# A change to a kernel

A Trainium2 kernel in raw Bass. Each change is traced through the code before it is run; then its result is given, and at the end why.

## The inputs

From the reference program:

~~~python
kernel_name = 'mk_vit_tower_cls_d1_tok_img1024_r4_aed929'
~~~

The reference program's inputs, by name, type and shape:

~~~text
x: float32 [32, 3, 96, 96]
cls_tok: float32 [1, 1, 256]
L0_tok_w: float32 [256, 768]
L0_tok_b: float32 [256]
L0_tok_cls_token: float32 [256]
L0_tok_pos: float32 [37, 256]
L0_attn_mask: int32 [2, 512]
L0_attn_Wq: float32 [256, 256]
L0_attn_Wk: float32 [256, 256]
L0_attn_Wv: float32 [256, 256]
L0_attn_gq: float32 [16]
L0_attn_bq: float32 [16]
L0_attn_gk: float32 [16]
L0_attn_bk: float32 [16]
L0_attn_Wo: float32 [256, 256]
L0_attn_bo: float32 [256]
L0_ffn_ln_gamma: float32 [256]
L0_ffn_ln_beta: float32 [256]
L0_ffn_abel_w: float32 [256, 256]
L0_ffn_abel_b: float32 [256]
L0_ffn_moe_gate_w: float32 [256, 8]
L0_ffn_moe_gate_b: float32 [8]
L0_ffn_ew1: float32 [8, 256, 512]
L0_ffn_eb1: float32 [8, 512]
L0_ffn_ew2: float32 [8, 512, 256]
L0_ffn_eb2: float32 [8, 256]
L0_ffn_gens: float32 [3, 256, 256]
L0_ffn_gc_w: float32 [512, 1]
L0_ffn_gc_b: float32 [1]
~~~

## The kernel

This version passes the check below. Parts that the changes do not touch are left out, as marked.

~~~python
from contextlib import ExitStack
import concourse.bass as bass
import numpy as np
from concourse import mybir
B, SEQ, D = 32, 38, 256
IPT = 3
T = IPT * SEQ
NT = -(-B // IPT)
TLAST = B * SEQ - (NT - 1) * T
FK = 6
NH, HD = 16, 16
VW = HD + 1
E, HID = 8, 512
NS = (2 * B * SEQ + E * 127) // 128
PW = D + E
EPS = 1e-5
NEG = -1e30
G = 3
# ... lines 19 to 32 stand in the diff
    ctx = ExitStack()
    with ctx:
        def sb(name, width, dt=fp32):
            return ctx.enter_context(nc.sbuf_tensor(name, [128, width], dt))
        def sem(name):
            return ctx.enter_context(nc.semaphore(name))
        xs_dram = nc.dram_tensor("xs_rows", (NS * 128, D), fp32, kind="Internal").ap()
        ys_dram = nc.dram_tensor("ys_rows", (NS * 128, D), fp32, kind="Internal").ap()
        patch_sb = sb("patch_sb", 4 * FK * T)
        wtok_sb = sb("wtok_sb", FK * D)
        wqkv_sb = sb("wqkv_sb", 2 * 3 * D)
# ... lines 44 to 49 stand in the diff
        con_sb = sb("con_sb", NCONST)
        idb_sb = sb("idb_sb", T, bf16)
        maskb_sb = sb("maskb_sb", T, bf16)
        h_sb = sb("h_sb", NT * D)
        hb_sb = sb("hb_sb", NT * D)
        h1_sb = sb("h1_sb", NT * D)
        qk_sb = sb("qk_sb", NT * 2 * D)
        v_sb = sb("v_sb", NT * NH * VW)
        stage_sb = sb("stage_sb", 2 * D)
# ... lines 59 to 65 stand in the diff
        attT_sb = sb("attT_sb", 2 * T)
        mv_sb = sb("mv_sb", 2 * NT)
        mv2_sb = sb("mv2_sb", 2 * NT)
        ss_sb = sb("ss_sb", NT * 2 * NH)
        half_sb = sb("half_sb", 1)
        r1_sb = sb("r1_sb", NT)
        rr_sb = sb("rr_sb", 6 * NT)
        mx_sb = sb("mx_sb", NH)
        rc_sb = sb("rc_sb", NH)
# ... lines 75 to 83 left out
            return t_[0:T, ds(k * w, w)]
        b2_sb = p_sb[:, 0:E * D]
        y_sb = p_sb[:, E * D:E * D + G * 512]
        yT_sb = wtok_sb
        b1_sb = qk_sb[:, 0:E * HID]
# ... lines 89 to 99 stand in the diff
        YT = [yT_sb[:, n * 512:(n + 1) * 512] for n in range(G)]
        hid_sb, hidT_sb = sq_sb, stage_sb
        zero_sb = h1_sb[:, 0:NS * D // 4]
        rt_sb = sq_sb[:, 0:8 * E * NT]
        cmp_sb = pT_sb[:, 0:NS * E]
        wc_sb = pT_sb[:, 256:256 + 4 * NH]
# ... lines 106 to 109 left out
        xs_sb, xsT_sb = qn_sb[:, 0:2 * D], qn_sb[:, 2 * D:4 * D]
        ys_sb = pT_sb
        bank = [ctx.enter_context(nc.psum_tensor(f"bank{n}", [128, 512], fp32)) for n in range(8)]
        d_tok = [sem(f"d_tok{k}") for k in range(FK)]
        d_con, d_qkv, d_w, d_exp = sem("d_con"), sem("d_qkv"), sem("d_w"), sem("d_exp")
        d_patch = [sem(f"d_patch{n}") for n in range(4)]
        d_zero, d_b, d_gen, d_scat = sem("d_zero"), sem("d_b"), sem("d_gen"), sem("d_scat")
        d_xs = [sem("d_xs0"), sem("d_xs1")]
        d_ys_c1 = [sem("d_ys0_c1"), sem("d_ys1_c1")]
        d_gather = [sem(f"d_gather{n}") for n in range(NT)]
        d_out = sem("d_out")
        consts_set, zero_set, half_set = sem("consts_set"), sem("zero_set"), sem("half_set")
        dve_chain, pool_chain = sem("dve_chain"), sem("pool_chain")
        embedded, h_added_cr = sem("embedded"), sem("h_added_cr")
        stats1, rstd1, hb_set = sem("stats1"), sem("rstd1"), sem("hb_set")
        w_centred, xh_set, xh_turned, xT_set_cr = sem("w_centred"), sem("xh_set"), sem("xh_turned"), sem("xT_set_cr")
        qk_made, v_made, qk_squared_cr, v_kept_cr, ss_set_cr = (
# ... lines 127 to 132 stand in the diff
        h1_stats, rstd2 = sem("h1_stats"), sem("rstd2")
        zs_set, z_turned, zT_set_cr, pre_made, pre_kept_cr = (
            sem("zs_set"), sem("z_turned"), sem("zT_set_cr"), sem("pre_made"), sem("pre_kept_cr"))
        top_set, idx_set, abel_set = sem("top_set"), sem("idx_set"), sem("abel_set")
        onehot_set, ranked, slots_set, experts_set = sem("onehot_set"), sem("ranked"), sem("slots_set"), sem("experts_set")
        gap_set, ratio_set, resid_set, abelw_set = sem("gap_set"), sem("ratio_set"), sem("resid_set"), sem("abelw_set")
        n_part, n_max, n_scaled, v_staged = sem("n_part"), sem("n_max"), sem("n_scaled"), sem("v_staged")
        x_made, x_kept, x_turned, x_evac, p_made, y_set = (
            sem("x_made"), sem("x_kept"), sem("x_turned"), sem("x_evac"), sem("p_made"), sem("y_set"))
        var_set, root_set = sem("var_set"), sem("root_set")
        z_bounded = sem("z_bounded")
        poly_set, stats_done = sem("poly_set"), sem("stats_done")
        s_made, s_kept_cr, s_turned, s_evac = sem("s_made"), sem("s_kept_cr"), sem("s_turned"), sem("s_evac")
        e_made, e_kept, e_turned, e_evac = sem("e_made"), sem("e_kept"), sem("e_turned"), sem("e_evac")
        xs_turned, xsT_set, hid_made, hid_biased_cr, gelu_set = (
            sem("xs_turned"), sem("xsT_set"), sem("hid_made"), sem("hid_biased_cr"), sem("gelu_set"))
        hid_turned_c1, hidT_set_c1, ys_made, ys_set_cr = sem("hid_turned_c1"), sem("hidT_set_c1"), sem("ys_made"), sem("ys_set_cr")
        m1_set, moe_set, moe_turned, moeT_set, rot_made, rot_kept, z_set = (
            sem("m1_set"), sem("moe_set"), sem("moe_turned"), sem("moeT_set"), sem("rot_made"), sem("rot_kept"), sem("z_set"))
        gexp_set, gate_set, diff_set, out_set = sem("gexp_set"), sem("gate_set"), sem("diff_set"), sem("out_set")
        ident = con_sb[:, K_ID:K_ID + 128]
        identT = con_sb[0:T, K_ID:K_ID + T]
        def col(c):
            return col_sb[:, c:c + 1]
        def pairs(eng, step, n):
# ... lines 158 to 183 stand in the diff
        def _(sp):
            sp.sem_inc(d_ys_c1[0], 16)
            sp.sem_inc(d_ys_c1[1], 16)
            sp.dma_start(patch_sb[:, 0:FK * T], patches[0]).then_inc(d_patch[0], 16)
            for k in range(FK):
                sp.dma_start(wtok_sb[:, k * D:(k + 1) * D], w_tok[:, k * D:(k + 1) * D]).then_inc(d_tok[k], 16)
            for t in range(1, 4):
                sp.dma_start(patch_sb[:, t * FK * T:(t + 1) * FK * T], patches[t]).then_inc(d_patch[t], 16)
            sp.dma_start(con_sb[:, :], consts).then_inc(d_con, 16)
            sp.dma_start(wqkv_sb[:, :], w_qkv).then_inc(d_qkv, 16)
            for t in range(4, NT):
                sp.wait_ge(embedded, t - 3)
                s = t % 4
                sp.dma_start(patch_sb[:, s * FK * T:(s + 1) * FK * T], patches[t]).then_inc(d_patch[s], 16)
            sp.dma_start(wo_sb[:, :], w_o).then_inc(d_w, 16)
            sp.dma_start(wpre_sb[:, :], w_pre).then_inc(d_w, 16)
            sp.wait_ge(zero_set, 1)
            zview = xs_dram.rearrange("(p a) d -> p (a d)", p=128)
            ZW = NS * D // 4
# ... lines 203 to 214 stand in the diff
            def store(j, s):
                sp.wait_ge(ys_set_cr, j + 3)
                sp.dma_start(ys_dram[ds(j * 128, 128), :], ys_sb[:, s * D:(s + 1) * D]).then_inc(d_ys_c1[s], 16)
            def slot_step(j, s):
                sp.wait_ge(xs_turned, j + 3)
                load(j + 4, s)
                store(j, s)
            sp.wait_ge(d_scat, 16 * 2 * NT)
            load(0, 0)
            load(1, 1)
            sp.wait_ge(y_set, G)
            sp.dma_start(b1_sb, b1.broadcast_to([128, E * HID])).then_inc(d_b, 16)
            for j in range(2):
                sp.wait_ge(xs_turned, j + 1)
                load(j + 2, j)
            pairs(sp, slot_step, NS - 4)
            for j in range(NS - 4, NS):
                store(j, j % 2)
            def out_tile(t):
                sp.wait_ge(out_set, t + 1)
                sp.dma_start(out[ds(t * T, T), :], h1_sb[0:T, ds(t * D, D)]).then_inc(d_out, 16)
            with sp.Fori(0, NT - 1) as t:
                out_tile(t)
            sp.wait_ge(out_set, NT)
            sp.dma_start(out[(NT - 1) * T:B * SEQ, :], h1_sb[0:TLAST, (NT - 1) * D:NT * D]).then_inc(d_out, 16)
            sp.wait_ge(d_out, 16 * NT)
        @block.gpsimd
        def _(pool):
# ... lines 243 to 251 left out
            def rstd_of(a, b, count):
# ... lines 253 to 255 left out
                pool.tensor_tensor(r1_sb[0:T, a:b], r1_sb[0:T, a:b], half_sb[0:T, :].broadcast_to([T, b - a]),
                                   ALU.pow).then_inc(rstd1, 1)
            rstd_of(0, 8, 8)
            rstd_of(8, NT, NT)
# ... lines 260 to 277 stand in the diff
                m2 = mv2_sb[0:T, 2 * a:2 * b].rearrange("p (t c) -> p t c", c=2)[:, :, 0]
                half = half_sb[0:T, :].broadcast_to([T, b - a])
                R = [rr_sb[0:T, n * NT + a:n * NT + b] for n in range(5)]
                link(pool.tensor_scalar(R[0], v2, EPS, None, ALU.add))
                link(pool.tensor_scalar(R[1], R[0], EPS, None, ALU.mult))
# ... lines 283 to 285 left out
                link(pool.tensor_tensor(R[2], m2, R[1], ALU.mult))
                link(pool.tensor_scalar(R[2], R[2], -1.0, None, ALU.mult))
                link(pool.tensor_tensor(R[3], m2, R[0], ALU.mult))
                link(pool.tensor_scalar(R[3], R[3], -1.0, None, ALU.mult))
# ... lines 290 to 314 left out
        def _(act):
            act.dma_start(row_sb[:, :], rows).then_inc(d_con, 16)
            act.dma_start(col_sb[:, :], cols).then_inc(d_con, 16)
            act.sem_inc(xT_set_cr, 2)
            act.sem_inc(qk_squared_cr, 2)
            act.sem_inc(evac_cr, 2)
            act.sem_inc(zT_set_cr, 2)
            act.sem_inc(hidT_set_c1, 1)
            def keep_xT(t, s):
                act.wait_ge(xh_turned, t + 1)
                nc.scalar.activation(xT_sb[:, s * 2 * T:(s + 1) * 2 * T], bank[s][:, 0:2 * T], ACT.Copy).then_inc(xT_set_cr, 1)
            def qkv_step(t, s, more=True):
# ... lines 327 to 329 left out
                nc.scalar.activation(qk_sb[0:T, ds(t * 2 * D, 2 * D)], bank[4 + s][0:T, :], ACT.Copy)
                act.wait_ge(ss_set_cr, t + 1)
                nc.scalar.activation(sq_sb[0:T, s * 2 * D:(s + 1) * 2 * D], bank[4 + s][0:T, :], ACT.Square).then_inc(qk_squared_cr, 1)
            act.wait_ge(d_con, 48)
            keep_xT(0, 0)
            def root(n):
                a, b = (0, 8 * 2 * NH) if n == 0 else (8 * 2 * NH, NT * 2 * NH)
                act.wait_ge(var_set, n + 1)
                nc.scalar.activation(newton_sb[0:T, a:b], ss_sb[0:T, a:b], ACT.Sqrt).then_inc(root_set, 1)
            pairs(act, qkv_step, 8)
            root(0)
            qkv_step(NT - 3, 0)
# ... lines 342 to 356 stand in the diff
                nc.scalar.activation(p, p, ACT.Exp).then_inc(probs_set, 1)
            def keep_pT(u, b, g):
                act.wait_ge(turned, u + 1)
                nc.scalar.activation(pT_sb[0:T, (g % 2) * 4 * T:(g % 2 + 1) * 4 * T], bank[b][0:T, 0:4 * T], ACT.Copy).then_inc(evac_cr, 1)
            def keep_attT(u, b):
# ... lines 362 to 370 stand in the diff
                    keep_attT(*u["A"])
                keep_pT(*u["P2"], 2)
                keep_pT(*u["P3"], 3)
# ... lines 374 to 381 stand in the diff
            keep_attT(*LAST_USE)
            act.wait_ge(rstd2, 1)
            def stage_z(t, s):
                nc.scalar.activation(stage_sb[0:T, s * D:(s + 1) * D], h1_sb[0:T, ds(t * D, D)], ACT.Identity,
                                     scale=rr_sb[0:T, ds(NT + t, 1)], bias=rr_sb[0:T, ds(2 * NT + t, 1)]).then_inc(zs_set, 1)
            def keep_zT(t, s):
                act.wait_ge(z_turned, t + 1)
                for c in range(2):
                    last = nc.scalar.activation(xT_sb[:, (2 * s + c) * T:(2 * s + c + 1) * T], bank[s][:, c * T:(c + 1) * T],
                                                ACT.Identity, scale=col(C_GAM + c), bias=col(C_BET + c))
# ... lines 392 to 402 left out
            pairs(act, pre_step, NT - 3)
# ... lines 404 to 408 left out
            nc.scalar.activation(h1_sb[0:T, :].rearrange("p (t d) -> p t d", d=D),
                                 v_sb[0:T, 0:NT * PW].rearrange("p (t d) -> p t d", d=PW)[:, :, 0:D], ACT.Gelu).then_inc(abel_set, 1)
            x = 0
            for dst, b0 in ((A2, 5), (A3, 2), (A4, 5)):
                for n in range(G):
                    x += 1
                    act.wait_ge(x_made, x)
                    nc.scalar.activation(dst[n], bank[b0 + n][:, :], ACT.Copy).then_inc(x_kept, 1)
            act.wait_ge(slots_set, 2)
            for n in range(G):
                act.wait_ge(x_turned, n + 1)
                nc.scalar.activation(A4T[n], bank[n % 2][:, :], ACT.Copy).then_inc(x_evac, 1)
            squarings = act.value_load(nrmi_sb[0:1, 2:3], min_val=SQUARINGS, max_val=20)
            with act.Fori(0, squarings) as j:
                for n in range(G):
                    act.wait_ge(s_turned, 3 * j + n + 1)
                    nc.scalar.activation(YT[n], bank[n][:, :], ACT.Copy).then_inc(s_evac, 1)
# ... lines 426 to 435 left out
            def slot_step(j, s, ahead=2):
                act.wait_ge(hid_turned_c1, j + 2)
                nc.scalar.activation(hidT_sb[:, :], bank[0][:, :], ACT.Copy).then_inc(hidT_set_c1, 1)
# ... lines 439 to 448 left out
            for n in range(2):
                act.wait_ge(e_turned, n + 1)
                nc.scalar.activation(YT[n], bank[4 + 2 * n][:, :], ACT.Copy).then_inc(e_evac, 1)
            def weigh(t):
# ... lines 453 to 456 left out
                nc.scalar.activation(sq_sb[0:n, s * D:(s + 1) * D], qk_sb[0:n, t * D:(t + 1) * D], ACT.Copy,
                                     scale=wt_sb[0:n, 2 * NT + t:2 * NT + t + 1]).then_inc(m1_set, 1)
            def keep_moeT(t):
                s = t % 2
                act.wait_ge(moe_turned, t + 1)
                nc.scalar.activation(xT_sb[:, s * 2 * T:(s + 1) * 2 * T], bank[s][:, 0:2 * T], ACT.Copy).then_inc(moeT_set, 1)
            def gate_exp(t):
                n = real(t)
                act.wait_ge(z_bounded, t + 1)
                nc.scalar.activation(z_sb[0:n, 2 * NT + t:2 * NT + t + 1], z_sb[0:n, NT + t:NT + t + 1], ACT.Exp,
                                     scale=-1.0).then_inc(gexp_set, 1)
# ... lines 468 to 475 left out
        def _(dve):
# ... lines 477 to 485 left out
            dve.sem_inc(h1_added_c1, 1)
            dve.wait_ge(d_con, 48)
            nc.vector.memset(z_sb[:, :], 0.0)
            nc.vector.tensor_copy(idb_sb[0:T, :], identT).then_inc(consts_set, 1)
            nc.vector.tensor_copy(maskb_sb[0:T, :], con_sb[0:T, K_MASK:K_MASK + T]).then_inc(consts_set, 1)
            link(nc.vector.tensor_tensor(row_sb[0:T, R_BASE:R_BASE + D], row_sb[0:T, R_BASE:R_BASE + D], row_sb[0:T, R_POS:R_POS + D], ALU.add))
            def stats(src, t):
                nc.vector.bn_stats(stat_sb[0:T, ds(6 * t, 6)], src[0:T, ds(t * D, D)]).then_inc(stats_done, 1)
# ... lines 494 to 505 left out
            def aggregate(dst, a, b, before, done):
                for t in range(a, b):
                    dve.wait_ge(stats_done, before + t + 1)
                    nc.vector.bn_aggr(dst[0:T, 2 * t:2 * t + 2], stat_sb[0:T, 6 * t:6 * t + 6]).then_inc(done, 1)
            aggregate(mv_sb, 0, 8, 0, stats1)
            dve.wait_ge(d_qkv, 16)
            for k in range(2):
# ... lines 513 to 516 left out
                nc.vector.tensor_tensor(w3, w3, m.unsqueeze(2).broadcast_to([128, 2 * NH, HD]), ALU.add).then_inc(w_centred, 1)
# ... lines 518 to 524 left out
            def norm_x(t, s):
                nc.vector.tensor_scalar(stage_sb[0:T, s * D:(s + 1) * D], h_sb[0:T, ds(t * D, D)],
                                        mv_sb[0:T, ds(2 * t, 1)], r1_sb[0:T, ds(t, 1)], ALU.subtract, ALU.mult).then_inc(xh_set, 1)
            def qkv_step(t, s, more=True):
# ... lines 529 to 533 left out
                nc.vector.tensor_copy(v[:, :, 0:HD], bank[2 + s][0:T, 0:D].rearrange("p (h d) -> p h d", d=HD)).then_inc(v_kept_cr, 1)
# ... lines 535 to 538 left out
            def variance(n):
                a, b = (0, 8 * 2 * NH) if n == 0 else (8 * 2 * NH, NT * 2 * NH)
                dve.wait_ge(ss_set_cr, (8 if n == 0 else NT) + 2)
                nc.vector.tensor_scalar(ss_sb[0:T, a:b], ss_sb[0:T, a:b], 1.0 / HD, EPS, ALU.mult, ALU.add).then_inc(var_set, 1)
            def newton(n):
                a, b = (0, 8 * 2 * NH) if n == 0 else (8 * 2 * NH, NT * 2 * NH)
                v, r = ss_sb[0:T, a:b], newton_sb[0:T, a:b]
                u = newton_sb[0:T, NT * 2 * NH + a:NT * 2 * NH + b]
                dve.wait_ge(root_set, n + 1)
                link(nc.vector.reciprocal(r, r))
                link(nc.vector.tensor_tensor(u, r, r, ALU.mult))
                link(nc.vector.tensor_tensor(u, u, v, ALU.mult))
                link(nc.vector.tensor_scalar(u, u, -0.5, 1.5, ALU.mult, ALU.add))
                link(nc.vector.tensor_tensor(v, r, u, ALU.mult))
# ... lines 553 to 555 left out
            pairs(dve, qkv_step, 8)
            variance(0)
            qkv_step(NT - 3, 0)
            newton(0)
            qkv_step(NT - 2, 1, False)
            qkv_step(NT - 1, 0, False)
            variance(1)
# ... lines 563 to 571 stand in the diff
                    for b in range(2):
                        sc = bank[4 + 2 * hf + b][0:T, 0:4 * T].rearrange("p (n m) -> p n m", n=4)
                        h0 = (2 * hf + b) * 4
                        last = nc.vector.tensor_reduce(mx_sb[0:T, h0:h0 + 4], sc, AX.X, ALU.max)
                    last.then_inc(max_set, 1)
                    dve.wait_ge(max_set, 2 * t + hf + 1)
                    for b in range(2):
                        sc = bank[4 + 2 * hf + b][0:T, 0:4 * T].rearrange("p (n m) -> p n m", n=4)
                        h0 = (2 * hf + b) * 4
                        p = p_sb[0:T, (s * NH + h0) * T:(s * NH + h0 + 4) * T].rearrange("p (n m) -> p n m", n=4)
                        last = nc.vector.tensor_tensor(p, sc, mx_sb[0:T, h0:h0 + 4].unsqueeze(2).broadcast_to([T, 4, T]), ALU.subtract)
                    last.then_inc(shifted_cr, 1)
            def add_output(t):
                dve.wait_ge(wo_made, t + 1)
                nc.vector.tensor_tensor(h1_sb[0:T, ds(t * D, D)], bank[3][0:T, 0:D], hb_sb[0:T, ds(t * D, D)],
                                        ALU.add).then_inc(h1_added_c1, 1)
            def attn_step(t, s):
# ... lines 589 to 604 stand in the diff
                dve.wait_ge(rc_set, t + 1)
                nc.vector.tensor_tensor(att_sb[0:T, s * D:(s + 1) * D].rearrange("p (h d) -> p h d", d=HD), pv[:, :, 0:HD],
                                        rc_sb[0:T, :].unsqueeze(2).broadcast_to([T, NH, HD]), ALU.mult).then_inc(att_set_c1, 1)
                if isinstance(t, int) and t == 8:
                    column_sums()
                if isinstance(t, int) and t == 9:
# ... lines 611 to 617 left out
            def scale_generators():
                dve.wait_ge(n_max, 1)
                link(nc.vector.tensor_scalar(nrm_sb[:, 8:9], nrm_sb[:, 7:8], 1.0 / THETA, None, ALU.mult))
# ... lines 621 to 623 left out
                link(nc.vector.tensor_scalar(nrmi_sb[:, 3:4], nrmi_sb[:, 2:3], -1.0, 127.0, ALU.mult, ALU.add))
                link(nc.vector.tensor_scalar(nrm_sb[:, 9:10].bitcast(i32), nrmi_sb[:, 3:4], 23, None, ALU.logical_shift_left))
                link(nc.vector.tensor_scalar(nrm_sb[:, 10:11], nrm_sb[:, 8:9], EXPM_LIMIT / THETA, 3e38, ALU.is_ge, ALU.mult))
                link(nc.vector.tensor_scalar(nrm_sb[:, 10:11], nrm_sb[:, 10:11], 1e10, None, ALU.mult))
                link(nc.vector.tensor_tensor(nrm_sb[:, 11:12], nrm_sb[:, 10:11], nrm_sb[:, 10:11], ALU.subtract))
                link(nc.vector.tensor_tensor(nrm_sb[:, 12:13], nrm_sb[:, 9:10], nrm_sb[:, 11:12], ALU.add))
                for m in (a_sb, aT_sb[:, :]):
# ... lines 631 to 642 stand in the diff
            dve.wait_ge(rstd2, 1)
            def pre_step(t, s):
                h1 = h1_sb[0:T, ds(t * D, D)]
                nc.vector.tensor_scalar(h_sb[0:T, ds(t * D, D)], h1, mv2_sb[0:T, ds(2 * t, 1)], rr_sb[0:T, ds(NT + t, 1)],
                                        ALU.subtract, ALU.mult)
                nc.vector.tensor_scalar(hb_sb[0:T, ds(t * D, D)], h1, rr_sb[0:T, ds(4 * NT + t, 1)], rr_sb[0:T, ds(3 * NT + t, 1)],
                                        ALU.mult, ALU.add)
                dve.wait_ge(pre_made, t + 1)
                nc.vector.tensor_tensor(v_sb[0:T, ds(t * PW, PW)], bank[2 + s][0:T, 0:PW], row_sb[0:T, R_PRE:R_PRE + PW],
                                        ALU.add).then_inc(pre_kept_cr, 1)
            pairs(dve, pre_step, NT - 1)
            pre_step(NT - 1, 0)
            dve.wait_ge(pre_kept_cr, NT + 2)
            for t in range(NT):
                nc.vector.max(top_sb[0:T, t * 8:(t + 1) * 8], v_sb[0:T, t * PW + D:(t + 1) * PW]).then_inc(top_set, 1)
            for t in range(NT):
                dve.wait_ge(top_set, t + 1)
                nc.vector.max_index(idx_sb[0:T, t * 8:(t + 1) * 8], top_sb[0:T, t * 8:(t + 1) * 8],
                                    v_sb[0:T, t * PW + D:(t + 1) * PW]).then_inc(idx_set, 1)
# ... lines 662 to 664 left out
            nc.vector.tensor_tensor(wt_sb[0:T, 0:NT], top3[:, :, 1], top3[:, :, 0], ALU.subtract).then_inc(gap_set, 1)
# ... lines 666 to 704 left out
            nc.vector.tensor_tensor(wt_sb[0:T, 3 * NT:4 * NT], wt_sb[0:T, NT:2 * NT], wt_sb[0:T, 2 * NT:3 * NT],
                                    ALU.mult).then_inc(resid_set, 1)
# ... lines 707 to 742 left out
            with dve.Fori(0, squarings) as j:
                for n in range(G):
                    dve.wait_ge(s_made, 3 * j + n + 1)
                    nc.vector.scalar_tensor_tensor(out=Y[n], in0=Y[n], scalar=2.0, in1=bank[5 + n][:, :],
                                                   op0=ALU.mult, op1=ALU.add).then_inc(s_kept_cr, 1)
# ... lines 748 to 776 left out
            def combine(t):
# ... lines 778 to 781 left out
                nc.vector.scalar_tensor_tensor(out=qn_sb[0:n, s * D:(s + 1) * D], in0=qk_sb[0:n, (NT + t) * D:(NT + t + 1) * D],
                                               scalar=wt_sb[0:n, 3 * NT + t:3 * NT + t + 1], in1=sq_sb[0:n, s * D:(s + 1) * D],
                                               op0=ALU.mult, op1=ALU.add).then_inc(moe_set, 1)
            def rotated(t):
# ... lines 786 to 788 left out
                nc.vector.tensor_tensor(mo, bank[2 + s][0:n, 0:D], qn_sb[0:n, s * D:(s + 1) * D], ALU.add).then_inc(rot_kept, 1)
                dve.wait_ge(rot_kept, t + 1)
                nc.vector.tensor_tensor_reduce(att_sb[0:n, s * D:(s + 1) * D], mo, row_sb[0:n, R_GW + D:R_GW + 2 * D], 1.0,
                                               z_sb[0:n, t:t + 1], ALU.mult, ALU.add, z_sb[0:n, NT + t:NT + t + 1]).then_inc(z_set, 1)
# ... lines 793 to 795 left out
            def result(t):
# ... lines 797 to 799 left out
                nc.vector.tensor_tensor(mo, mo, o, ALU.subtract).then_inc(diff_set, 1)
# ... lines 801 to 804 left out
                nc.vector.scalar_tensor_tensor(out=o, in0=mo, scalar=g, in1=hb_sb[0:n, t * D:(t + 1) * D],
                                               op0=ALU.mult, op1=ALU.add).then_inc(out_set, 1)
# ... lines 807 to 815 left out
        def _(pe):
# ... lines 817 to 833 left out
            def turn_two(dst, src):
                for c in range(2):
                    last = nc.tensor.transpose(dst[:, c * T:(c + 1) * T], src[:, c * 128:(c + 1) * 128], identT)
# ... lines 837 to 854 left out
                last.then_inc(v_made, 1)
            pe.wait_ge(w_centred, 2)
            turn_x(0, 0)
            pairs(pe, qkv_step, NT - 1)
# ... lines 859 to 885 stand in the diff
                for n in range(4):
                    h0 = (s * NH + 4 * g + n) * T
                    last = nc.tensor.transpose(bank[b][0:T, n * T:(n + 1) * T], p_sb[0:T, h0:h0 + T], identT)
                last.then_inc(turned, 1)
            def values(t, s, g, u, b):
                pe.wait_ge(evac_cr, u + 3)
                if g == 0:
# ... lines 893 to 899 stand in the diff
                last.then_inc(pv_made, 1)
            def turn_att(t, s, u, b):
                pe.wait_ge(att_set_c1, t + 2)
                pe.wait_ge(evac_cr, u + 1)
                turn_two(bank[b], att_sb[0:T, s * D:(s + 1) * D]).then_inc(turned, 1)
            def output(t, u, b):
                pe.wait_ge(evac_cr, u + 3)
                pe.wait_ge(h1_added_c1, t + 1)
                for k in range(2):
                    last = nc.tensor.matmul(bank[3][0:T, 0:D], attT_sb[:, k * T:(k + 1) * T], wo_sb[:, k * D:(k + 1) * D],
# ... lines 910 to 920 stand in the diff
                    turn_att(t - 1, 1 - s, *u["A"])
                values(t, s, 0, *u["P0"])
                turn_probs(t, s, 2, *u["P2"])
                values(t, s, 1, *u["P1"])
                if "A" in u:
                    output(t - 1, *u["A"])
# ... lines 927 to 935 stand in the diff
            def turn_z(t, s):
                pe.wait_ge(zs_set, t + 1)
                pe.wait_ge(zT_set_cr, t + 1)
                turn_two(bank[s], stage_sb[0:T, s * D:(s + 1) * D]).then_inc(z_turned, 1)
            def pre_step(t, s, more=True):
# ... lines 941 to 944 left out
                for k in range(2):
                    last = nc.tensor.matmul(bank[2 + s][0:T, 0:PW], xT_sb[:, (2 * s + k) * T:(2 * s + k + 1) * T],
                                            wpre_sb[:, k * PW:(k + 1) * PW], start=(k == 0), stop=(k == 1))
                last.then_inc(pre_made, 1)
            turn_z(0, 0)
            pairs(pe, pre_step, NT - 1)
            pre_step(NT - 1, 0, False)
            def rank():
                pe.wait_ge(onehot_set, 1)
                L = E * NT
                for b, k in ((0, K_LOW), (1, K_ONE)):
                    last = nc.tensor.matmul(bank[b][0:T, 0:L], con_sb[0:T, k:k + T], rt_sb[0:T, 2 * L:3 * L], start=True, stop=True)
                last.then_inc(ranked, 1)
            def product(dst, xT, y):
# ... lines 959 to 970 left out
            for n in range(G):
                product(bank[5 + n], AT[n], A[n]).then_inc(x_made, 1)
# ... lines 973 to 987 left out
            for m in range(2):
                for n in range(G):
                    pe.wait_ge(x_evac, n + 1)
                    pe.wait_ge(poly_set, G * m + n + 1)
                    product(bank[(2, 5)[m] + n], A4T[n], poly[n]).then_inc(p_made, 1)
# ... lines 993 to 1001 left out
            pe.wait_ge(d_exp, 32)
# ... lines 1003 to 1081 left out
def _constants():
    con = np.zeros((128, NCONST), np.float32)
    p = np.arange(128)
    con[:, K_ID:K_ID + 128] = np.eye(128)
    q, m = np.meshgrid(np.arange(T), np.arange(T), indexing="ij")
    con[:T, K_MASK:K_MASK + T] = np.where((q // SEQ == m // SEQ) & (m <= q), 0.0, NEG)
    con[:, K_LOW:K_LOW + 128] = p[:, None] < p[None, :]
    con[:, K_ONE:K_ONE + 128] = 1.0
    con[:, K_IOTA:K_IOTA + 32] = np.arange(32)
    con[TLAST:, K_INV + NT - 1] = 100.0
    con[:, K_SEG:K_SEG + E * NT] = (np.arange(E * NT) % NT != 0)
    return con
def kernel(x, cls_tok, L0_tok_w, L0_tok_b, L0_tok_cls_token, L0_tok_pos, L0_attn_mask, L0_attn_Wq, L0_attn_Wk, L0_attn_Wv,
           L0_attn_gq, L0_attn_bq, L0_attn_gk, L0_attn_bk, L0_attn_Wo, L0_attn_bo, L0_ffn_ln_gamma, L0_ffn_ln_beta,
# ... lines 1096 to 1099 left out
    f32 = np.float32
    P = 16
    x = np.asarray(x)
    C, W = x.shape[1], x.shape[2] // P
    patches = x.reshape(B, C, W, P, W, P).transpose(0, 2, 4, 1, 3, 5).reshape(B, W * W, C * P * P)
    tok = np.zeros((NT * IPT, SEQ, C * P * P), f32)
# ... lines 1106 to 1116 stand in the diff
    for n in range(IPT):
        r = n * SEQ
        rows[r, R_BASE:R_BASE + D] = np.asarray(cls_tok).reshape(D)
        rows[r + 1, R_BASE:R_BASE + D] = L0_tok_cls_token
        rows[r + 2:r + SEQ, R_BASE:R_BASE + D] = L0_tok_b
        rows[r + 1:r + SEQ, R_POS:R_POS + D] = L0_tok_pos
    rows[:, R_BO:R_BO + D] = L0_attn_bo
    rows[:, R_PRE:R_PRE + D] = L0_ffn_abel_b
# ... lines 1125 to 1130 stand in the diff
        "w_tok": _rows_to_partitions(np.asarray(L0_tok_w).T),
        "w_qkv": _rows_to_partitions(np.concatenate([L0_attn_Wq, L0_attn_Wk, L0_attn_Wv]).T),
        "w_o": _rows_to_partitions(np.asarray(L0_attn_Wo).T),
        "w_pre": _rows_to_partitions(np.concatenate([L0_ffn_abel_w, L0_ffn_moe_gate_w], axis=1)),
        "w1": _rows_to_partitions(L0_ffn_ew1),
        "w2": _rows_to_partitions(L0_ffn_ew2),
        "b1": np.asarray(L0_ffn_eb1).reshape(1, E * HID),
        "b2": np.asarray(L0_ffn_eb2).reshape(1, E * D),
        "gens": _rows_to_partitions(gens),
        "gens_t": _rows_to_partitions(gens.transpose(0, 2, 1)),
        "cols": cols, "rows": rows, "consts": _constants(),
    }
    nc = bacc.Bacc("TRN2", target_bir_lowering=False, num_devices=1)
    arrays = {f"in_{k}": np.ascontiguousarray(v) for k, v in arrays.items()}
# ... lines 1145 to 1149 left out
~~~

## The check

Each version is built for the chip and then run in the instruction-level simulator with its race detector on. The run must end, and the outputs must be finite and agree with the reference within bounds. A version can fail by a data race, a semaphore race, a deadlock, NaN or inf, wrong values, a read of memory that it has not written, or a refusal by the build. The simulator fills memory that was never written with NaN and refuses most reads of bytes that still belong to an earlier tile.

## Change 1, to the kernel above

~~~diff
--- before.py
+++ after.py
@@ -19,14 +19,16 @@
 SQUARINGS = 4
 THETA = 1.7
 EXPM_LIMIT = 3.925724783138660 * 2.0 ** 17
-C_GQ, C_BQ, C_GK, C_BK, C_GAM, C_BET, C_EPS = 0, 1, 2, 4, 6, 8, 10
-NCOL = 12
+C_GAM, C_BET = 0, 2
+NCOL = 4
 R_BASE, R_POS, R_BO, R_PRE, R_GW, R_GCB = 0, D, 2 * D, 3 * D, 3 * D + PW, 5 * D + PW
-NROW = 5 * D + PW + 1
-K_ID, K_MASK, K_LOW, K_ONE, K_IOTA, K_INV, K_SEG, K_SEG8 = 0, 128, 256, 384, 512, 544, 566, 654
-NCONST = 664
+R_QK = R_GCB + 1
+NROW = R_QK + 4 * HD
+K_ID, K_MASK, K_LOW, K_ONE, K_IOTA, K_INV, K_SEG = 0, 128, 256, 384, 512, 544, 566
+NCONST = 654
 def vit_kernel(nc, patches, w_tok, w_qkv, w_o, w_pre, w1, w2, b1, b2, gens, gens_t,
                cols, rows, consts, out):
+    f32r = mybir.dt.float32r
     fp32, bf16, i32, u32 = mybir.dt.float32, mybir.dt.bfloat16, mybir.dt.int32, mybir.dt.uint32
     ALU, ACT, AX = mybir.AluOpType, mybir.ActivationFunctionType, mybir.AxisListType
     ds = bass.ds
@@ -44,6 +46,12 @@
         wo_sb = sb("wo_sb", 2 * D)
         wpre_sb = sb("wpre_sb", 2 * PW)
         w1_sb = sb("w1_sb", E * 2 * HID)
+        with ExitStack() as early:
+            def early_sb(name, width, dt):
+                return early.enter_context(nc.sbuf_tensor(name, [128, width], dt))
+            parts_sb = early_sb("parts_sb", 2 * 8 * D, f32r)
+            qkT_sb = early_sb("qkT_sb", 2 * 16 * T, f32r)
+            ident_r = early_sb("ident_r", T, f32r)
         w2_sb = sb("w2_sb", E * 4 * D)
         col_sb = sb("col_sb", NCOL)
         row_sb = sb("row_sb", NROW)
@@ -59,7 +67,7 @@
         xT_sb = sb("xT_sb", 2 * 2 * T)
         sq_sb = sb("sq_sb", 2 * 2 * D)
         qn_sb = sb("qn_sb", 2 * 2 * D)
-        qkT_sb = sb("qkT_sb", 2 * 6 * T)
+        spare_sb = sb("spare_sb", 2 * 512)
         p_sb = sb("p_sb", 2 * NH * T)
         pT_sb = sb("pT_sb", 2 * 4 * T)
         att_sb = sb("att_sb", 2 * D)
@@ -89,11 +97,21 @@
         a_sb, aT_sb = patch_sb[:, 0:G * 512], wqkv_sb
         keep_v_sb = sq_sb[:, 0:2 * NH * VW]
         newton_sb = p_sb[:, 0:2 * NT * 2 * NH]
+        gain_sb, shift_sb = wtok_sb[:, 0:2 * D], wtok_sb[:, 2 * D:4 * D]
+        def parts(s, k, low):
+            at = (2 * s + k) * 4 * D
+            p = parts_sb[0:T, at:at + 4 * D]
+            if k == 0:
+                return p.rearrange("p (h a b d) -> p h a b d", a=2, b=2, d=HD)[:, :, low, :, :]
+            return p.rearrange("p (h a b d) -> p h a b d", a=2, b=2, d=HD)[:, :, :, low, :]
+        def normed(s, k):
+            at = (2 * s + k) * D
+            return qn_sb[0:T, at:at + D].rearrange("p (h d) -> p h d", d=HD).unsqueeze(2).broadcast_to([T, NH, 2, HD])
         A2 = [qk_sb[:, n * 512:(n + 1) * 512] for n in range(G)]
         A3 = [qk_sb[:, (3 + n) * 512:(4 + n) * 512] for n in range(G)]
         A4 = [qk_sb[:, (6 + n) * 512:(7 + n) * 512] for n in range(G)]
-        poly = [qk_sb[:, 9 * 512:10 * 512], qk_sb[:, 10 * 512:11 * 512], qkT_sb[:, 0:512]]
-        A4T = [qkT_sb[:, 512:1024], sq_sb[:, 0:512], sq_sb[:, 512:1024]]
+        poly = [qk_sb[:, 9 * 512:10 * 512], qk_sb[:, 10 * 512:11 * 512], spare_sb[:, 0:512]]
+        A4T = [spare_sb[:, 512:1024], sq_sb[:, 0:512], sq_sb[:, 512:1024]]
         A = [a_sb[:, n * 512:(n + 1) * 512] for n in range(G)]
         AT = [aT_sb[:, n * 512:(n + 1) * 512] for n in range(G)]
         Y = [y_sb[:, n * 512:(n + 1) * 512] for n in range(G)]
@@ -127,6 +145,8 @@
             sem("qk_made"), sem("v_made"), sem("qk_squared_cr"), sem("v_kept_cr"), sem("ss_set_cr"))
         rstd_qk = sem("rstd_qk")
         qn_set, turned, evac_cr = sem("qn_set"), sem("turned"), sem("evac_cr")
+        gains_set, scaled_set, affine_set, high_set, low_set, idr_set = (
+            sem("gains_set"), sem("scaled_set"), sem("affine_set"), sem("high_set"), sem("low_set"), sem("idr_set"))
         scored, shifted_cr, max_set, probs_set = sem("scored"), sem("shifted_cr"), sem("max_set"), sem("probs_set")
         pv_made, rc_set, att_set_c1, wo_made, h1_added_c1 = (
             sem("pv_made"), sem("rc_set"), sem("att_set"), sem("wo_made"), sem("h1_added"))
@@ -158,26 +178,28 @@
             with eng.Fori(0, n // 2) as i:
                 step(2 * i, 0)
                 step(2 * i + 1, 1)
-        def uses(t):
+        QK = ["Q0", "Q1", "K0", "K1"]
+        def names_of(t):
             known = isinstance(t, int)
-            names = ["T"] * (not known or t <= NT - 3) + ["P0", "P1"] + ["A"] * (not known or t > 0) + ["P2", "P3"]
-            if known:
-                first = 2 + sum(len(uses(n)) for n in range(t)) if t else 2
-            else:
-                first = 6 * t + 1
-            return {name: (first + n, (first + n) % 2 if known else (1 + n) % 2) for n, name in enumerate(names)}
-        LAST_USE = (6 * NT - 1, 1)
+            return (QK if not known or t <= NT - 3 else []) + ["P0", "P1"] + (["A"] if not known or t > 0 else []) + ["P2", "P3"]
+        def first_use(t):
+            if isinstance(t, int):
+                return 8 + sum(len(names_of(n)) for n in range(t))
+            return 9 * t + 7
+        def uses(t, s):
+            odd = first_use(t) % 2 if isinstance(t, int) else (s + 1) % 2
+            return {name: (first_use(t) + n, (odd + n) % 2) for n, name in enumerate(names_of(t))}
+        LAST_USE = (first_use(NT), first_use(NT) % 2)
         def real(t):
             return T if t < NT - 1 else TLAST
         def last_tile(t):
             return isinstance(t, int) and t == NT - 1
         def attn_tiles(eng, step):
             step(0, 0)
-            step(1, 1)
-            with eng.Fori(1, 4) as i:
-                step(2 * i, 0)
+            with eng.Fori(0, 3) as i:
                 step(2 * i + 1, 1)
-            for t in range(8, NT):
+                step(2 * i + 2, 0)
+            for t in range(7, NT):
                 step(t, t % 2)
         block = ctx.enter_context(nc.Block())
         @block.sync
@@ -203,12 +225,12 @@
             for n in range(4):
                 sp.dma_start(zview[:, n * ZW:(n + 1) * ZW], zero_sb).then_inc(d_zero, 16)
             sp.dma_start(w1_sb[:, :], w1).then_inc(d_exp, 16)
-            sp.dma_start(w2_sb[:, :], w2).then_inc(d_exp, 16)
             sp.wait_ge(embedded, NT)
             sp.dma_start(a_sb, gens).then_inc(d_gen, 16)
             sp.wait_ge(v_made, NT)
             sp.dma_start(aT_sb[:, :], gens_t).then_inc(d_gen, 16)
             sp.wait_ge(h1_added_c1, NT + 1)
+            sp.dma_start(w2_sb[:, :], w2).then_inc(d_exp, 16)
             sp.dma_start(b2_sb, b2.broadcast_to([128, E * D])).then_inc(d_b, 16)
             def load(j, s):
                 sp.dma_start(xs_sb[:, s * D:(s + 1) * D], xs_dram[ds(j * 128, 128), :]).then_inc(d_xs[s], 16)
@@ -260,18 +282,39 @@
             bo = row_sb[0:T, R_BO:R_BO + D].unsqueeze(1).broadcast_to([T, NT, D])
             pool.tensor_tensor(hb_sb[0:T, :].rearrange("p (t d) -> p t d", d=D),
                                h_sb[0:T, :].rearrange("p (t d) -> p t d", d=D), bo, ALU.add).then_inc(hb_set, 1)
+            for n in range(2):
+                for at, dst in ((R_QK, gain_sb), (R_QK + 2 * HD, shift_sb)):
+                    v = row_sb[0:T, at + n * HD:at + (n + 1) * HD].unsqueeze(1).broadcast_to([T, NH, HD])
+                    pool.tensor_copy(dst[0:T, n * D:(n + 1) * D].rearrange("p (h d) -> p h d", d=HD), v).then_inc(gains_set, 1)
+            pool.wait_ge(gains_set, 4)
+            def affine(t, s):
+                qk = qn_sb[0:T, s * 2 * D:(s + 1) * 2 * D]
+                pool.wait_ge(qn_set, t + 1)
+                pool.tensor_tensor(qk, qk, gain_sb[0:T, :], ALU.mult).then_inc(scaled_set, 1)
+                pool.wait_ge(scaled_set, t + 1)
+                pool.tensor_tensor(qk, qk, shift_sb[0:T, :], ALU.add).then_inc(affine_set, 1)
             def stage_v(t, s):
                 pool.tensor_copy(keep_v_sb[0:T, s * NH * VW:(s + 1) * NH * VW], v_sb[0:T, ds(t * NH * VW, NH * VW)]).then_inc(v_staged, 1)
-            def stage_step(t, s):
+            def pool_step(t, s):
+                if not isinstance(t, int) or t <= NT - 5:
+                    affine(t + 4, s)
                 pool.wait_ge(pv_made, 4 * t + 4)
                 stage_v(t + 2, s)
+            affine(0, 0)
+            affine(1, 1)
             pool.wait_ge(ss_set_cr, NT + 2)
             stage_v(0, 0)
             stage_v(1, 1)
-            pairs(pool, stage_step, 8)
+            affine(2, 0)
+            affine(3, 1)
+            pool_step(0, 0)
+            with pool.Fori(0, 3) as i:
+                pool_step(2 * i + 1, 1)
+                pool_step(2 * i + 2, 0)
+            pool_step(7, 1)
             pool.wait_ge(n_part, 1)
             pool.partition_all_reduce(nrm_sb[:, 7:8], nrm_sb[:, 6:7], 128, bass.bass_isa.ReduceOp.max).then_inc(n_max, 1)
-            stage_step(NT - 3, 0)
+            pool_step(8, 0)
             def rstd_pair(a, b, count):
                 pool.wait_ge(h1_stats, count)
                 v2 = mv2_sb[0:T, 2 * a:2 * b].rearrange("p (t c) -> p t c", c=2)[:, :, 1]
@@ -342,15 +385,14 @@
             qkv_step(NT - 2, 1)
             qkv_step(NT - 1, 0, False)
             root(1)
-            def keep_qkT(u, s, b):
+            def high(t, s):
+                act.wait_ge(affine_set, t + 1)
+                nc.scalar.activation(parts(s, 0, 0), normed(s, 0), ACT.Copy)
+                nc.scalar.activation(parts(s, 1, 0), normed(s, 1), ACT.Copy).then_inc(high_set, 1)
+            def keep_qkT(u, s, b, quarter):
                 act.wait_ge(turned, u + 1)
-                qT = qkT_sb[:, s * 6 * T:s * 6 * T + 2 * T]
-                kT = qkT_sb[:, s * 6 * T + 2 * T:(s + 1) * 6 * T].rearrange("p (c j m) -> p c j m", c=2, j=2)
-                nc.scalar.activation(qT, bank[b][:, 0:2 * T], ACT.Identity, scale=col(C_GQ), bias=col(C_BQ))
-                for j in range(2):
-                    last = nc.scalar.activation(kT[:, :, j, :], bank[b][:, 2 * T:4 * T].rearrange("p (c m) -> p c m", c=2),
-                                                ACT.Identity, scale=col(C_GK + j), bias=col(C_BK + j))
-                last.then_inc(evac_cr, 1)
+                nc.scalar.activation(qkT_sb[:, (4 * s + quarter) * 4 * T:(4 * s + quarter + 1) * 4 * T],
+                                     bank[b][:, 0:4 * T].bitcast(f32r), ACT.Copy).then_inc(evac_cr, 1)
             def exp_half(t, s, hf):
                 act.wait_ge(shifted_cr, 2 * t + hf + 3)
                 p = p_sb[0:T, (s * NH + hf * 8) * T:(s * NH + hf * 8 + 8) * T]
@@ -362,9 +404,12 @@
                 act.wait_ge(turned, u + 1)
                 nc.scalar.activation(attT_sb[:, :], bank[b][:, 0:2 * T], ACT.Copy).then_inc(evac_cr, 1)
             def attn_step(t, s):
-                u = uses(t)
-                if "T" in u:
-                    keep_qkT(*u["T"][0:1], s, u["T"][1])
+                u = uses(t, s)
+                if not isinstance(t, int) or t <= NT - 4:
+                    high(t + 3, 1 - s)
+                for n, name in enumerate(QK):
+                    if name in u:
+                        keep_qkT(u[name][0], s, u[name][1], n)
                 keep_pT(*u["P0"], 0)
                 keep_pT(*u["P1"], 1)
                 if "A" in u:
@@ -374,8 +419,12 @@
                 if not last_tile(t):
                     exp_half(t + 1, 1 - s, 0)
                     exp_half(t + 1, 1 - s, 1)
-            keep_qkT(0, 0, 0)
-            keep_qkT(1, 1, 1)
+            act.wait_ge(idr_set, 1)
+            for t in range(3):
+                high(t, t % 2)
+                if t < 2:
+                    for n in range(4):
+                        keep_qkT(4 * t + n, t, n % 2, n)
             exp_half(0, 0, 0)
             exp_half(0, 0, 1)
             attn_tiles(act, attn_step)
@@ -563,9 +612,15 @@
             dve.wait_ge(d_zero, 16 * 4)
             dve.wait_ge(hb_set, 1)
             def norm_qk(t, s):
+                if not isinstance(t, int) or t >= 2:
+                    dve.wait_ge(low_set, t - 1)
                 r = ss_sb[0:T, ds(t * 2 * NH, 2 * NH)].unsqueeze(2).broadcast_to([T, 2 * NH, HD])
                 nc.vector.tensor_tensor(qn_sb[0:T, s * 2 * D:(s + 1) * 2 * D].rearrange("p (g d) -> p g d", d=HD),
                                         qk_sb[0:T, ds(t * 2 * D, 2 * D)].rearrange("p (g d) -> p g d", d=HD), r, ALU.mult).then_inc(qn_set, 1)
+            def low(t, s):
+                dve.wait_ge(high_set, t + 1)
+                nc.vector.tensor_tensor(parts(s, 0, 1), normed(s, 0), parts(s, 0, 0), ALU.subtract)
+                nc.vector.tensor_tensor(parts(s, 1, 1), normed(s, 1), parts(s, 1, 0), ALU.subtract).then_inc(low_set, 1)
             def shift(t, s):
                 for hf in range(2):
                     dve.wait_ge(scored, 2 * t + hf + 1)
@@ -589,16 +644,18 @@
                 first = isinstance(t, int) and t < 1
                 if not last_tile(t):
                     if not first:
-                        dve.wait_ge(turned, 6 * t + 1)
+                        dve.wait_ge(turned, first_use(t))
                     shift(t + 1, 1 - s)
                 if not first:
-                    if not isinstance(t, int) or t >= 2:
-                        dve.wait_ge(h1_added_c1, t)
                     add_output(t - 1)
-                    if not isinstance(t, int) or t >= 2:
-                        stats(h1_sb, t - 2)
+                if not isinstance(t, int) or t <= NT - 5:
+                    norm_qk(t + 4, s)
+                if not first:
+                    dve.wait_ge(h1_added_c1, t + 1)
                 if not isinstance(t, int) or t <= NT - 4:
-                    norm_qk(t + 3, 1 - s)
+                    low(t + 3, 1 - s)
+                if not first:
+                    stats(h1_sb, t - 1)
                 dve.wait_ge(pv_made, 4 * t + 4)
                 pv = bank[2][0:T, 0:NH * VW].rearrange("p (h d) -> p h d", d=VW)
                 nc.vector.reciprocal(rc_sb[0:T, :], pv[:, :, HD]).then_inc(rc_set, 1)
@@ -631,12 +688,16 @@
                     nc.vector.tensor_scalar(m, m, nrm_sb[:, 12:13], None, ALU.mult).then_inc(n_scaled, 1)
             norm_qk(0, 0)
             norm_qk(1, 1)
+            nc.vector.tensor_copy(ident_r[0:T, :], identT).then_inc(idr_set, 1)
             newton(1)
+            low(0, 0)
+            norm_qk(2, 0)
+            low(1, 1)
+            norm_qk(3, 1)
             shift(0, 0)
-            norm_qk(2, 0)
+            low(2, 0)
             attn_tiles(dve, attn_step)
             add_output(NT - 1)
-            stats(h1_sb, NT - 2)
             dve.wait_ge(h1_added_c1, NT + 1)
             stats(h1_sb, NT - 1)
             aggregate(mv2_sb, 8, NT, NT, h1_stats)
@@ -859,27 +920,26 @@
             qkv_step(NT - 1, 0, False)
             pe.wait_ge(consts_set, 2)
             pe.wait_ge(d_w, 32)
-            def turn_qk(t, s, u, b):
-                pe.wait_ge(qn_set, t + 1)
+            def turn_qk(t, s, u, b, quarter):
+                if quarter == 0:
+                    pe.wait_ge(low_set, t + 1)
                 pe.wait_ge(evac_cr, u + 1)
-                for c in range(4):
-                    last = nc.tensor.transpose(bank[b][:, c * T:(c + 1) * T], qn_sb[0:T, s * 2 * D + c * 128:s * 2 * D + (c + 1) * 128], identT)
+                for n in range(4):
+                    at = s * 8 * D + (4 * quarter + n) * 8 * HD
+                    last = nc.tensor.transpose(bank[b][:, n * T:(n + 1) * T].bitcast(f32r), parts_sb[0:T, at:at + 8 * HD], ident_r[0:T, :])
                 last.then_inc(turned, 1)
             mask4 = maskb_sb[0:T, :].unsqueeze(1).broadcast_to([T, 4, T])
-            def scores(t, s, evacuated):
-                pe.wait_ge(evac_cr, evacuated)
-                q0, k0 = s * 6 * T, s * 6 * T + 2 * T
-                for hf in range(2):
-                    pe.wait_ge(shifted_cr, 2 * t + hf + 1)
-                    for r in (2 * hf, 2 * hf + 1):
-                        nc.tensor.matmul(bank[4 + r][0:T, 0:4 * T], idb_sb[0:T, :], mask4, start=True, stop=False, skip_group_check=True)
-                    for c in range(2):
-                        for r in (2 * hf, 2 * hf + 1):
-                            last = nc.tensor.matmul(bank[4 + r][0:T, c * 2 * T:(c + 1) * 2 * T],
-                                                    qkT_sb[32 * r:32 * r + 32, q0 + c * T:q0 + (c + 1) * T],
-                                                    qkT_sb[32 * r:32 * r + 32, k0 + c * 2 * T:k0 + (c + 1) * 2 * T],
-                                                    start=False, stop=True, skip_group_check=True)
-                    last.then_inc(scored, 1)
+            def scores(t, s, hf):
+                pe.wait_ge(shifted_cr, 2 * t + hf + 1)
+                for b in (4 + 2 * hf, 5 + 2 * hf):
+                    nc.tensor.matmul(bank[b][0:T, 0:4 * T], idb_sb[0:T, :], mask4, start=True, stop=False, skip_group_check=True)
+                for n in range(8):
+                    h = 8 * hf + n
+                    rows = slice(64 * (h % 2), 64 * (h % 2) + 64)
+                    q0, k0 = (16 * s + h // 2) * T, (16 * s + 8 + h // 2) * T
+                    last = nc.tensor.matmul(bank[4 + h // 4][0:T, (h % 4) * T:(h % 4 + 1) * T], qkT_sb[rows, q0:q0 + T],
+                                            qkT_sb[rows, k0:k0 + T], start=False, stop=True, skip_group_check=True)
+                last.then_inc(scored, 1)
             def turn_probs(t, s, g, u, b):
                 pe.wait_ge(probs_set, 2 * t + g // 2 + 1)
                 pe.wait_ge(evac_cr, u + 1)
@@ -893,7 +953,7 @@
                     pe.wait_ge(att_set_c1, t + 1)
                     pe.wait_ge(v_staged, t + 1)
                 for n in range(4):
-                    h = 8 * (n // 2) + 2 * g + n % 2
+                    h = 4 * g + n
                     v0 = (s * NH + h) * VW
                     last = nc.tensor.matmul(bank[2][0:T, h * VW:(h + 1) * VW], pT_sb[0:T, ((g % 2) * 4 + n) * T:((g % 2) * 4 + n + 1) * T],
                                             keep_v_sb[0:T, v0:v0 + VW], start=True, stop=True, skip_group_check=True)
@@ -910,11 +970,14 @@
                                             start=(k == 0), stop=(k == 1))
                 last.then_inc(wo_made, 1)
             def attn_step(t, s):
-                u = uses(t)
-                if "T" in u:
-                    turn_qk(t + 2, s, *u["T"])
-                if not last_tile(t):
-                    scores(t + 1, 1 - s, 4 if isinstance(t, int) and t == 0 else 6 * t + 3)
+                u = uses(t, s)
+                for hf in range(2):
+                    if QK[2 * hf] in u:
+                        turn_qk(t + 2, s, *u[QK[2 * hf]], 2 * hf)
+                        turn_qk(t + 2, s, *u[QK[2 * hf + 1]], 2 * hf + 1)
+                    if not last_tile(t):
+                        pe.wait_ge(evac_cr, 8 + 2 if isinstance(t, int) and t == 0 else first_use(t) - 2)
+                        scores(t + 1, 1 - s, hf)
                 turn_probs(t, s, 0, *u["P0"])
                 turn_probs(t, s, 1, *u["P1"])
                 if "A" in u:
@@ -927,9 +990,12 @@
                 turn_probs(t, s, 3, *u["P3"])
                 values(t, s, 2, *u["P2"])
                 values(t, s, 3, *u["P3"])
-            turn_qk(0, 0, 0, 0)
-            turn_qk(1, 1, 1, 1)
-            scores(0, 0, 3)
+            for t in range(2):
+                for n in range(4):
+                    turn_qk(t, t, 4 * t + n, n % 2, n)
+            pe.wait_ge(evac_cr, 4 + 2)
+            scores(0, 0, 0)
+            scores(0, 0, 1)
             attn_tiles(pe, attn_step)
             turn_att(NT - 1, 0, *LAST_USE)
             output(NT - 1, *LAST_USE)
@@ -1106,11 +1172,6 @@
     tok[:B, 2:] = patches
     tok = tok.reshape(NT, T, FK, 128).transpose(0, 3, 2, 1).reshape(NT, 128, FK * T)
     cols = np.zeros((128, NCOL), f32)
-    even = (np.arange(128) // HD) % 2 == 0
-    cols[:, C_GQ], cols[:, C_BQ] = np.tile(L0_attn_gq, 8), np.tile(L0_attn_bq, 8)
-    for j, mine in enumerate((even, ~even)):
-        cols[mine, C_GK + j] = np.tile(L0_attn_gk, 8)[mine]
-        cols[mine, C_BK + j] = np.tile(L0_attn_bk, 8)[mine]
     cols[:, C_GAM:C_GAM + 2] = np.asarray(L0_ffn_ln_gamma).reshape(2, 128).T
     cols[:, C_BET:C_BET + 2] = np.asarray(L0_ffn_ln_beta).reshape(2, 128).T
     rows = np.zeros((128, NROW), f32)
@@ -1125,6 +1186,7 @@
     rows[:, R_PRE + D:R_PRE + PW] = L0_ffn_moe_gate_b
     rows[:, R_GW:R_GW + 2 * D] = np.asarray(L0_ffn_gc_w).reshape(2 * D)
     rows[:, R_GCB] = np.asarray(L0_ffn_gc_b)
+    rows[:, R_QK:R_QK + 4 * HD] = np.concatenate([L0_attn_gq, L0_attn_gk, L0_attn_bq, L0_attn_bk])
     gens = np.asarray(L0_ffn_gens)
     arrays = {
         "patches": tok,
~~~

### Trace

1. Hunks, in order.
- Constants: `NCOL` shrinks; `R_QK` adds 64 floats to `row_sb`.
- SBUF: `parts_sb`, `qkT_sb`, `ident_r` (f32r) in an `early` scope closed before `w2_sb`; `spare_sb` replaces the old `qkT_sb` under `poly[2]`, `A4T[0]`.
- Views: `gain_sb`, `shift_sb` in `wtok_sb`; `parts`, `normed`.
- Six new semaphores; `uses` renumbered with four QK turns a tile; `attn_tiles` re-peeled.
- SP: the `w2` load moves behind `h1_added_c1 >= NT + 1`.
- Pool: gain copies, `affine` in place on `qn_sb`, `pool_step`.
- ACT: `high`, one-copy `keep_qkT`. DVE: `low`, new waits, `stats` reordered.
- PE: f32r transposes, per-head `scores`, `h = 4 * g + n`. Host: gains in `rows`.

2. Numbering. NT = 11, T = 114. `names_of(0)` has 8 names, tiles 1 to 8 have 9. `first_use(1)` = 16 = 9+7; `first_use(6)` = 61 = 54+7. Loop parity: t odd, s = 1 gives even, and 16, 34 are even; t = 2, s = 0 gives odd, and 25 is odd. `first_use(9)` = 88, (10) = 93, (11) = 98, so `LAST_USE` = (98, 0). Bank equals u mod 2 throughout, and `evac_cr >= u + 1` with credit 2 means use u−2 is evacuated.

3. Space and aliasing. The early scope holds 16384 + 14592 + 456 = 31432 bytes; `w2_sb` is 8·4·256·4 = 32768 bytes, so reuse of the freed range stays inside `w2_sb`. Growth is `spare_sb` 4096 against the old 5472. Does the `w2` DMA overwrite live data? `h1_added_c1 >= 12` needs `add_output(10)`, after `wo_made` 11, the last PE attention matmul; matmuls complete in program order (the Trainium skill, "TensorE: Matmul & The Clock Gate"). ACT's `high` and `keep_qkT` fed PE through `low_set` and `evac_cr`. That wait closes it.

4. `gain_sb` in `wtok_sb`. Do Pool's copies overwrite weights that the embedding matmuls still read? Pool has passed `rstd_of(8, NT, NT)`, whose count NT belongs to statistics of all embedded tiles; its wait lines are left out. `gains_set >= 4` orders the copies before `affine`.

5. `qn_sb` slot chain. `norm_qk(t)` waits `low_set >= t - 1`, so `low(t-2)` and, through `high_set`, `high(t-2)` have finished reading the slot. Then `qn_set`, `scaled_set`, `affine_set`, `high_set`, `low_set`, each at t+1. Tiles 0 to 10 each get one of every stage: `norm_qk` 0–3 plus t+4 for t ≤ 6; `low` 0–2 plus t+3 for t ≤ 7; `affine` matches.

6. `parts_sb` slot reuse. `high(2, 0)` follows `keep_qkT(3)`, which waited `turned >= 4`: tile 0's transposes are done. `high(t+3, 1-s)` overwrites tile t+1's parts, turned in step t−1, where ACT waited for them in `keep_qkT`; for t = 0 the prologue's `turned >= 8` covers it. `low` inherits this through `high_set`.

7. `qkT_sb`. Writes: `keep_qkT` of tile t+2 into slot s needs `turned` from a PE transpose issued after `scores(t)` of step t−1. Reads: `scores(t+1)` needs tile t+1's four copies, uses F−9 to F−6 with F = `first_use(t)`, so `evac_cr >= F - 3`; the wait is F−2. At t = 1: uses 8–11, need 14, wait 14. At t = 9: uses 79–82, need 85, wait 86. At t = 0: need 10, wait 10. Prologue: need 6, wait 6. All are met.

8. Deadlock? PE `turn_qk(t+2)` needs `low(t+2)` from DVE step t−1, which needs `high(t+2)` at the head of ACT step t−1, which needs `affine(t+2)` at the head of `pool_step(t-2)`, which needs `norm_qk(t+2)` in DVE step t−2 and `pv_made` of t−3. All earlier. `scores(t+1, hf)` waits `shifted_cr >= 2t+3+hf`; with a starting credit of 2 (implied by `exp_half`'s +3) that is `shift(t)`. `pool_step(7)` needs `pv_made >= 32`, and `n_part` follows in DVE step 8, whose `pv_made >= 36` needs nothing of Pool later than `stage_v(8)` from step 6. No cycle appears.

9. DVE neighbours. `dve.wait_ge(turned, first_use(t))` is met by P3's transpose of t−1, so `p_sb` slot 1−s is free. `h1_added_c1 >= t + 1` is `add_output(t-1)` done before `stats(t-1)`; stats 0–9 come from steps 1–10, and 10 from the tail. `mx_sb` and `rc_sb` keep their waits. `ident_r` reaches PE through `idr_set`, `high_set`, `low_set`.

10. Values. Each head has 64 columns: q gives hi, hi, lo, lo; k gives hi, lo, hi, lo. The dot product is (hi+lo)·(hi+lo). A 128-column chunk holds two heads; q chunk c lands at (16s + c)·T, k at (16s + 8 + c)·T, matching `q0`, `k0`. Head h sits in bank 4 + h//4, `shift` puts it at h0 = 4·(bank−4), and `h = 4 * g + n` agrees.

11. Score matmuls and row tiles. `rows = slice(64 * (h % 2), 64 * (h % 2) + 64)`, output `bank[4 + h // 4][0:T, ...]`. For hf = 0: h = 0 rows 0–63 into bank 4, h = 1 rows 64–127 into bank 4, h = 2 rows 0–63, h = 3 rows 64–127, all bank 4, partitions 0–113; h = 4–7 alternate likewise in bank 5. The removed code bound rows `32 * r` to `bank[4 + r]`, one row tile a bank. Does anything separate h = 0 from h = 1? The loop holds no wait, and only `last` increments. The Trainium skill, "TensorE: Matmul & The Clock Gate", takes the tile's row from the operands' start partition and has matmuls of distinct row groups run concurrently. "PSUM — Partial Sum Buffer" states that different row tiles may not access one bank at once, that software must synchronise them, and that two such writes of one tiling mode into one bank × quadrant raise the collision. Disjoint columns do not help. The conflict is first met in `scores(0, 0, 0)` and recurs in every call.

12. f32r legality. ACT and DVE write f32r to SBUF, PE transposes f32r into a 4-byte PSUM view, 456 columns within a bank. Whether the builder accepts these forms, or a 64-row f32r matmul accumulating on the bf16 mask matmul, the Trainium skill does not say. The mask matmul's `start=True` covers the columns that the later matmuls add to.

13. Weighing. The semaphore chains, slots and arithmetic close on printed lines. A refusal of an f32r form would come earlier, but nothing printed shows one. The fault shown by the code is step 11: unsynchronised writes from two row tiles into one PSUM bank, present on every schedule from the first `scores` call. The forecast is a PSUM bank conflict, reported as a data race.

Verdict before the run: it fails with a data race (chance of passing: 30 in 100).

### Result

The version failed with a data race.

~~~text
PsumBankConflict: PSUM bank conflict (core 0): PE WRITE(bank4) and the earlier PE WRITE(bank4) both use PSUM bank 4, partitions 0-31, and nothing orders them: the earlier instruction is PE instruction #167 and engine PE is only synchronized with PE instructions through #156. PSUM collision: two Tensor Engine matmuls from different row tiles (stationary operands at SBUF partitions 0 and 64, tiling mode 64x128) write the same PSUM bank quadrant (partitions 0-113 and 0-113) without ordering. The PE array runs different row tiles of one tiling mode concurrently; on trn2 this is NRT error 1004 (PSUM_COLLISION) at 4 or more fp32 columns per matmul and silently wrong sums at 1-2 columns.
Prior Instruction I-2548 :  PE Matmult out=[dt.float32@bank4_set:[[512, 114], [1, 114]]] in=[dt.float32r@qkT_sb_set+912:[[3648, 64], [1, 114]], dt.float32r@qkT_sb_set:[[3648, 64], [1, 114]]] start_tensor_calc=False stop_tensor_calc=True tile_size=(64, 128) tile_position=(0, 0) 
Current Instruction I-2549 :  PE Matmult out=[dt.float32@bank4_set+114:[[512, 114], [1, 114]]] in=[dt.float32r@qkT_sb_set+234384:[[3648, 64], [1, 114]], dt.float32r@qkT_sb_set+233472:[[3648, 64], [1, 114]]] start_tensor_calc=False stop_tensor_calc=True tile_size=(64, 128) tile_position=(64, 0) 
~~~

## Trying a fix

Step 11 found it: I-2548 and I-2549 are heads 0 and 1, stationary rows 0 and 64, at columns 0 and 114 of bank4. Binding head parity to a bank within each half separates them; `values` must follow the new order.

~~~diff
--- before.py
+++ after.py
@@ -938,5 +938,5 @@
                     rows = slice(64 * (h % 2), 64 * (h % 2) + 64)
                     q0, k0 = (16 * s + h // 2) * T, (16 * s + 8 + h // 2) * T
-                    last = nc.tensor.matmul(bank[4 + h // 4][0:T, (h % 4) * T:(h % 4 + 1) * T], qkT_sb[rows, q0:q0 + T],
+                    last = nc.tensor.matmul(bank[4 + 2 * hf + n % 2][0:T, (n // 2) * T:(n // 2 + 1) * T], qkT_sb[rows, q0:q0 + T],
                                             qkT_sb[rows, k0:k0 + T], start=False, stop=True, skip_group_check=True)
                 last.then_inc(scored, 1)
@@ -954,5 +954,5 @@
                     pe.wait_ge(v_staged, t + 1)
                 for n in range(4):
-                    h = 4 * g + n
+                    h = 8 * (g // 2) + 2 * n + g % 2
                     v0 = (s * NH + h) * VW
                     last = nc.tensor.matmul(bank[2][0:T, h * VW:(h + 1) * VW], pT_sb[0:T, ((g % 2) * 4 + n) * T:((g % 2) * 4 + n + 1) * T],
~~~

Banks 4 and 6 now take only rows 0-63, banks 5 and 7 only rows 64-127, four heads each, so no bank mixes 64-row tiles. Position 4g + n holds head 8(g // 2) + 2n + g % 2, the head that `values` now picks for V and its output columns. No count or space changes. The main risk is a later fault in the large change that this early stop hid. Chance of passing: 80 in 100.

The patched version passed the check.

The patch cures the fault: the two row tiles no longer share a bank, and no wait is added. The clean run, not made on a chip, tests both hunks together only. It gives up only the change's head order, `h = 4 * g + n`. The forecast's "Banks 4 and 6 now take only rows 0-63" holds for head matmuls alone: the mask matmul on `idb_sb[0:T, :]` writes banks 4 to 7 from rows 0-113.

## Why change 1 failed

The deciding rule is in the Trainium skill, "PSUM — Partial Sum Buffer": different row tiles may not access one bank at the same time, and software must synchronise them. Before the change, the head matmuls on rows `32 * r` wrote only `bank[4 + r]`, one row tile of their tiling mode per bank.

A run on a chip would be expected to fail too: the page reports error 1004 from 4 fp32 columns per matmul, and these write 114 (not run on a chip).

The trace in hindsight. Step 11 decided it, with the right cause and place. Step 4 rested on left-out wait lines in `rstd_of`; step 8 inferred the credit of 2 on `shifted_cr` and placed `n_part` in DVE step 8 although the line that raises it is left out; step 3 assumed that `w2_sb` starts where the freed range starts. Step 3 also gave `spare_sb` as the only growth: `row_sb` grows by 64 floats, 256 bytes, which the 1376 bytes saved by `spare_sb` outweigh. Step 13's claim that the chains and slots close on printed lines is therefore too strong. The patched version keeps those lines unchanged and ran clean in the simulator. Step 12's doubt is settled for the build and the simulator, which accept the f32r copies, transposes and 64-row matmuls; the chip is not run. The trace named no second fault, and the patched run showed none.

To carry over. When a change alters which SBUF partitions feed matmuls of fewer than 128 rows, or which PSUM bank they write, list the pair (start partition, bank) for all matmuls that no wait separates, not only for neighbours. Among matmuls of one tiling mode, each bank quadrant must be written from one row tile unless a wait that covers the earlier matmul or an explicit drain stands between; disjoint columns do not suffice. The 114-row mask matmuls, of another tiling mode, write the same banks without a wait in the patched version.
